# A change to a kernel

A Trainium2 kernel in Tile. Each change is traced through the code before it is run; then its result is given, and at the end why.

## The inputs

From the reference program:

~~~python
kernel_name = 'mk_conv_preact_d4_conv_nchw64_d9e0af'
~~~

The reference program's inputs, by name, type and shape:

~~~text
x: float32 [16, 64, 128, 128]
L0_conv_conv_w: float32 [64, 64]
L2_conv_W: float32 [64, 64, 3, 3]
L2_conv_b: float32 [64]
L3_conv_w_bin: float32 [64, 64, 3, 3]
L3_conv_w1x1: float32 [64, 64, 1, 1]
L3_conv_b1x1: float32 [64]
L3_conv_gamma: float32 [64]
L3_conv_beta: float32 [64]
~~~

## The kernel

This version passes the check below.

~~~python
from contextlib import ExitStack
import numpy as np
import concourse.bass as bass
import concourse.tile as tile
from concourse import mybir
from concourse._compat import with_exitstack
F32 = mybir.dt.float32
AF = mybir.ActivationFunctionType
ALU = mybir.AluOpType
AX = mybir.AxisListType
B, C, H, W = 16, 64, 128, 128
P = 128
HW = H * W
HH = H // 2
NP = H // 2
R = 8
NS = HH // R
EARLY = 3
CP = 4
GN_EPS = 1e-5
BN_EPS = 1e-5
TO_SLOTS = [(0, 0, 1, 0), (0, 1, 0, 0), (0, 1, 1, 1), (1, 0, 0, 1), (1, 0, 1, 2), (1, 1, 0, 2)]
TO_PAIRS = [(0, 0, 0, 1), (0, 0, 1, 0), (0, 1, 0, 0), (1, 0, 1, 2), (1, 1, 0, 2), (1, 1, 1, 1)]
PLANE = NP * W
def single(table, n):
    for o in range(2):
        planes = [i for m, i, half, _ in table if (m, half) == (n, o)]
        if len(planes) == 1:
            return o, planes[0]
NAMES = [("I", P), ("same", P), ("hsame", P), ("gavg", P), ("gmean", P), ("bnavg", P), ("Id", C), ("q", 1),
         ("keep0", 1), ("keep1", 1), ("lower", 1), ("upper", 1)]
AT = {}
K_END = 0
for _n, _w in NAMES:
    AT[_n] = (K_END, K_END + _w)
    K_END += _w
class InOrder:
    def __init__(self, tc, engine):
        self.tc, self.engine = tc, engine
    def __getattr__(self, name):
        call = getattr(self.engine, name)
        def ordered(*args, **kwargs):
            return self.tc.keep_in_program_order(call(*args, **kwargs))
        return ordered
def constants():
    k = np.zeros((P, K_END), np.float32)
    p = np.arange(P)
    ch = p % C
    def put(name, a):
        k[:, AT[name][0]:AT[name][1]] = a
    same = ch[:, None] == ch[None, :]
    pair = ch[:, None] // 2 == ch[None, :] // 2
    put("I", np.eye(P))
    put("same", same)
    put("hsame", 0.5 * same)
    put("gavg", 0.25 * pair)
    put("gmean", pair / (2.0 * HW))
    put("bnavg", (ch[:, None] == (p // 2)[None, :]) / (B * HW))
    put("Id", ch[:, None] == np.arange(C)[None, :])
    put("q", 0.25)
    put("keep0", (~((ch >= C // 4) & (ch < C // 2)))[:, None])
    put("keep1", (~(ch < C // 4))[:, None])
    put("lower", (p < C)[:, None])
    put("upper", (p >= C)[:, None])
    return k
@with_exitstack
def tile_kernel(ctx: ExitStack, tc: tile.TileContext, x, cw_h, w2_t, b2, wbin_t, w1_t, b1, gamma, beta, consts, out):
    nc = tc.nc
    pe, dve, act, sp, pool = (InOrder(tc, e) for e in (nc.tensor, nc.vector, nc.scalar, nc.sync, nc.gpsimd))
    PSUM = bass.MemoryType.PSUM
    cpool = ctx.enter_context(tc.tile_pool(name="cpool", bufs=1))
    dram = ctx.enter_context(tc.tile_pool(name="dram", bufs=1, space=bass.MemoryType.DRAM))
    small = ctx.enter_context(tc.tile_pool(name="small", bufs=4))
    kc = cpool.tile([P, K_END], F32, name="kc")
    nc.sync.dma_start(kc, consts)
    def k(name):
        return kc[:, AT[name][0]:AT[name][1]]
    def load_const(src, shape, name):
        t = cpool.tile(shape, F32, name=name)
        nc.sync.dma_start(t, src)
        return t
    cwh = load_const(cw_h, [P, C], "cwh")
    b2_sb = load_const(b2, [P, 1], "b2_sb")
    b1_sb = load_const(b1, [P, 1], "b1_sb")
    gamma_sb = load_const(gamma, [P, 1], "gamma_sb")
    beta_sb = load_const(beta, [P, 1], "beta_sb")
    bn_sum = cpool.tile([P, B * NS], F32, name="bn_sum")
    bn_sq = cpool.tile([P, B * NS], F32, name="bn_sq")
    x2_d = [dram.tile([W + 2 * C * PLANE + W], F32, name=f"x2_d{b}") for b in range(B)]
    x3_d = [dram.tile([C * HW], F32, name=f"x3_d{b}") for b in range(B)]
    y_d = [dram.tile([C * HW], F32, name=f"y_d{b}") for b in range(B)]
    def flat(ap):
        return ap.rearrange("p j w -> p (j w)")
    def halves(d, h, r0, n):
        v = d[0:C * HW].rearrange("(c r) -> c r", r=HW)
        return v[:, (h * HH + r0) * W:(h * HH + r0 + n) * W]
    def pairs(d, s):
        return d.rearrange("(c j s w) -> c j s w", j=NP, s=2, w=W)[:, :, s, :]
    def planes(d, shift=0):
        return d[W + shift:W + shift + 2 * C * PLANE].rearrange("(p j w) -> p j w", j=NP, w=W)
    with ExitStack() as ph:
        wpool = ph.enter_context(tc.tile_pool(name="wpool", bufs=1))
        xin = ph.enter_context(tc.tile_pool(name="xin", bufs=2))
        work = ph.enter_context(tc.tile_pool(name="work", bufs=2))
        ring = ph.enter_context(tc.tile_pool(name="ring", bufs=2))
        stp = ph.enter_context(tc.tile_pool(name="stp", bufs=2))
        ps_two = ph.enter_context(tc.tile_pool(name="ps_two", bufs=2, space=PSUM))
        ps_one = ph.enter_context(tc.tile_pool(name="ps_one", bufs=1, space=PSUM))
        ps_po = ph.enter_context(tc.tile_pool(name="ps_po", bufs=1, space=PSUM))
        ps_g = ph.enter_context(tc.tile_pool(name="ps_g", bufs=1, space=PSUM))
        ps_sm = ph.enter_context(tc.tile_pool(name="ps_sm", bufs=1, space=PSUM))
        def sv(name, n=1):
            return small.tile([P, n], F32, tag=name, name=name)
        bank = ps_sm.tile([P, 512], F32, name="bank")
        turn = [0]
        def sm(n, rows=P):
            if n > 8:
                return bank[0:rows, P:P + n]
            turn[0] = (turn[0] + 1) % 16
            return bank[0:rows, 8 * turn[0]:8 * turn[0] + n]
        xw = wpool.tile([P, W // 2, C + 1, 2], F32, name="xw")
        nc.gpsimd.memset(xw[:, :, C, :], 1.0)
        xh = wpool.tile([P, 3, R + 2, W + 2], F32, name="xh")
        nc.gpsimd.memset(xh, 0.0)
        junk = wpool.tile([P, R * W], mybir.dt.bfloat16, name="junk")
        wbd = wpool.tile([P, P], F32, name="wbd")
        nc.gpsimd.memset(wbd, 0.0)
        w2 = wpool.tile([P, 3, 3, P], F32, name="w2")
        w3 = wpool.tile([P, 3, 3, P], F32, name="w3")
        nc.gpsimd.memset(w2, 0.0)
        nc.gpsimd.memset(w3, 0.0)
        for slot, i, o, ky in TO_SLOTS:
            nc.scalar.dma_start(w2[i * C:(i + 1) * C, slot, :, o * C:(o + 1) * C], w2_t[:, ky])
        w0 = wpool.tile([P, P], F32, name="w0")
        nc.gpsimd.memset(w0, 0.0)
        wb = work.tile([P, R + 1, W + 2], F32, tag="u", name="wb")
        wb = flat(wb)[0:C, 0:9 * C].rearrange("p (y x c) -> p y x c", y=3, x=3)
        w1 = work.tile([P, R, W + 2], F32, tag="e", name="w1", bufs=1)[0:C, 0, 0:C]
        nc.scalar.dma_start(wb, wbin_t)
        nc.scalar.dma_start(w1, w1_t)
        for ky in range(3):
            pw = sm(3 * C, rows=C).rearrange("p (k c) -> p k c", k=3)
            for kx in range(3):
                nc.tensor.matmul(pw[:, kx, :], wb[:, ky, kx, :], w1, start=True, stop=True)
            for slot, i, o, kk in TO_PAIRS:
                if kk == ky:
                    nc.vector.tensor_copy(w3[i * C:(i + 1) * C, slot, :, o * C:(o + 1) * C], pw)
        packed = {}
        for name, w, table in (("pk2", w2, TO_SLOTS), ("pk3", w3, TO_PAIRS)):
            nc.vector.tensor_add(w[:, 2], w[:, 0], w[:, 1])
            packed[name] = wpool.tile([P, 2, C], F32, name=name)
            for n in range(2):
                o, i = single(table, n)
                for kx, half in ((1, i), (0, 1 - i)):
                    nc.vector.tensor_copy(
                        packed[name][half * C:(half + 1) * C, n], w[i * C:(i + 1) * C, n, kx, o * C:(o + 1) * C]
                    )
        diffs, twins = {}, {}
        for name in ("d2", "d3"):
            diffs[name] = wpool.tile([P, 2, CP, W + 2], F32, name=name)
            nc.gpsimd.memset(diffs[name], 0.0)
            twins[name] = wpool.tile([P, 2, CP, W + 2], F32, name=f"q{name}")
            nc.gpsimd.memset(twins[name], 0.0)
        chains = []
        def tick():
            for c in list(chains):
                if next(c, chains) is chains:
                    chains.remove(c)
        def rstd(mE, eps):
            me = sv("me", 2)
            dve.tensor_copy(me, mE)
            nv = sv("nv")
            dve.scalar_tensor_tensor(nv, me[:, 0:1], me[:, 0:1], me[:, 1:2], op0=ALU.mult, op1=ALU.subtract)
            var = sv("var")
            dve.tensor_scalar(var, nv, -1.0, eps, op0=ALU.mult, op1=ALU.add)
            yield
            sd = sv("sd")
            act.activation(sd, var, AF.Sqrt)
            yield
            r0 = sv("r0")
            dve.reciprocal(r0, sd)
            e = sv("e")
            dve.scalar_tensor_tensor(e, var, r0, r0, op0=ALU.mult, op1=ALU.mult)
            dve.tensor_scalar(e, e, -0.5, 1.5, op0=ALU.mult, op1=ALU.add)
            r = sv("r")
            dve.tensor_mul(r, r0, e)
            return r, me[:, 0:1]
        def coefficients(st, avg, put):
            s2 = sv("s2", 2)
            dve.tensor_reduce(s2, st, axis=AX.X, op=ALU.add)
            pm = sm(2)
            pe.matmul(pm, k(avg), s2, start=True, stop=True)
            yield
            r, mean = yield from rstd(pm, GN_EPS)
            co = sv("co", 2)
            dve.tensor_copy(co[:, 0:1], r)
            dve.scalar_tensor_tensor(co[:, 1:2], mean, -1.0, r, op0=ALU.mult, op1=ALU.mult)
            put(co)
        lead = {}
        def gram_chain(b, pg):
            gs = stp.tile([P, C + 1], F32, tag="gs", name=f"gs_{b}", bufs=1)
            dve.tensor_copy(gs, pg)
            gd = sm(C + 1)
            pe.matmul(gd, k("same"), gs, start=True, stop=True)
            yield
            g = stp.tile([P, C + 1], F32, tag="g", name=f"g_{b}", bufs=1)
            dve.tensor_scalar_mul(g, gd, 1.0 / HW)
            mu = g[:, C:C + 1]
            st = sv("st0", 2)
            dve.tensor_copy(st[:, 0:1], mu)
            junk0 = stp.tile([P, C], F32, tag="junk0", name=f"junk0_{b}", bufs=1)
            dve.scalar_tensor_tensor(
                junk0, g[:, 0:C], 1.0, k("Id"), op0=ALU.mult, op1=ALU.mult, accum_out=st[:, 1:2]
            )
            pm = sm(2)
            pe.matmul(pm, k("gavg"), st, start=True, stop=True)
            yield
            r, mean = yield from rstd(pm, GN_EPS)
            vv = sv("vv", 5)
            dve.tensor_scalar_mul(vv[:, 0:1], mu, -1.0)
            dve.tensor_sub(vv[:, 1:2], mu, mean)
            dve.tensor_copy(vv[:, 2:3], mu)
            dve.tensor_sub(vv[:, 3:4], mu, mean)
            dve.tensor_scalar_mul(vv[:, 4:5], mean, -1.0)
            pr = sm(2 * P, rows=2)
            pe.matmul(pr[:, 0:P], vv[:, 0:2], k("hsame"), start=True, stop=True)
            pe.matmul(pr[:, P:2 * P], vv[:, 2:4], k("hsame"), start=True, stop=True)
            yield
            rw = stp.tile([2, 2 * P], F32, tag="rw", name=f"rw_{b}", bufs=1)
            dve.tensor_copy(rw, pr)
            yield
            pc = sm(C)
            pe.matmul(pc, rw[:, 0:P], rw[:, P:P + C], start=True, stop=True)
            yield
            cs = stp.tile([P, 2, C], F32, tag="cs", name=f"cs_{b}", bufs=1)
            for s in range(2):
                dve.tensor_add(cs[:, s, :], pc, g[:, 0:C])
            rc = stp.tile([P, C], F32, tag="rc", name=f"rc_{b}", bufs=1)
            dve.tensor_scalar(rc, cwh, r, 0.5, op0=ALU.mult, op1=ALU.mult)
            csf = cs.rearrange("p s c -> p (s c)")
            pq = sm(C)
            pe.matmul(pq, csf, rc, start=True, stop=True)
            yield
            r2 = sv("r2")
            dve.tensor_mul(r2, r, r)
            for s in range(2):
                rows = slice(s * C, (s + 1) * C)
                dve.tensor_scalar_mul(wbd[rows, rows], pq[rows], r2[rows])
            ad = stp.tile([P, C], F32, tag="ad", name=f"ad_{b}", bufs=1)
            dve.scalar_tensor_tensor(ad, pq, r2, k("Id"), op0=ALU.mult, op1=ALU.add)
            abd = stp.tile([P, P], F32, tag="abd", name=f"abd_{b}", bufs=EARLY + 3)
            dve.tensor_add(abd, wbd, k("I"))
            yield
            pd = sm(C + 3)
            pe.matmul(pd[:, 0:C], csf, ad, start=True, stop=True)
            pe.matmul(pd[:, C:C + 2], abd, vv[:, 2:4], start=True, stop=True)
            pe.matmul(pd[:, C + 2:C + 3], wbd, vv[:, 4:5], start=True, stop=True)
            yield
            pp = stp.tile([P, 2, C], F32, tag="pp", name=f"pp_{b}", bufs=1)
            for s in range(2):
                dve.tensor_mul(pp[:, s, :], pd[:, 0:C], ad)
            av = sv("av", 3)
            dve.tensor_copy(av, pd[:, C:C + 3])
            pk = sm(1)
            pe.matmul(pk, pp.rearrange("p s c -> p (s c)"), k("q"), start=True, stop=True)
            yield
            bias = sv("bias")
            dve.tensor_copy(bias, av[:, 2:3])
            st1 = sv("st1", 2)
            dve.tensor_add(st1[:, 0:1], av[:, 0:1], bias)
            t = sv("t1")
            dve.scalar_tensor_tensor(t, av[:, 1:2], av[:, 1:2], pk, op0=ALU.mult, op1=ALU.subtract)
            dve.scalar_tensor_tensor(
                st1[:, 1:2], st1[:, 0:1], st1[:, 0:1], t, op0=ALU.mult, op1=ALU.subtract
            )
            pm = sm(2)
            pe.matmul(pm, k("gavg"), st1, start=True, stop=True)
            yield
            r, mean = yield from rstd(pm, GN_EPS)
            co = stp.tile([P, 4], F32, tag="co1", name=f"co1_{b}", bufs=EARLY + 3)
            dve.tensor_copy(co[:, 0:1], r)
            dve.tensor_sub(co[:, 1:2], bias, mean)
            dve.tensor_mul(co[:, 1:2], co[:, 1:2], r)
            dve.reciprocal(co[:, 2:3], r)
            dve.tensor_copy(co[:, 3:4], mean)
            lead[b] = abd, co
        class Gram:
            first, last = 0, NS + 1
            def __init__(self, b):
                self.b, self.xr, self.w = b, {}, 0
            def at(self, i, q):
                b = self.b
                CG = C // 8
                if i < NS:
                    if q == 0 and i != 1:
                        for m in range(i + (1 if i == 2 else 2) if i else 0, min(i + 3, NS)):
                            t = xin.tile([P, CG, W], F32, tag="xr", name=f"xr_{b}_{m}", bufs=3)
                            sp.dma_start(t, x[b].rearrange("c h w -> h c w")[:, m * CG:(m + 1) * CG, :])
                            self.xr[m] = t
                    if q == 3 and i > 0:
                        for m in (0, 1) if i == 1 else (i,):
                            act.copy(
                                xw[:, :, m * CG:(m + 1) * CG, :].rearrange("p w c t -> p c w t"),
                                self.xr.pop(m).rearrange("p c (w t) -> p c w t", t=2),
                            )
                    return
                n = 4 * (i - NS) + q
                if n == 0:
                    self.pg = ps_g.tile([P, CP, W], F32, tag="g", name=f"pg_{b}")[:, 0, 0:C + 1]
                for _ in range(22 if n < 4 else 20 if n < 6 else 0):
                    w = self.w
                    s = w % 2
                    pe.matmul(
                        self.pg[s * C:(s + 1) * C, :], xw[:, w // 2, 0:C, s], xw[:, w // 2, :, s],
                        start=(w < 2), stop=(w >= W - 2),
                    )
                    self.w += 1
                if n == 6:
                    chains.append(gram_chain(b, self.pg))
        lo, hi = slice(0, C), slice(C, P)
        def cols(o):
            return slice(o * C, (o + 1) * C)
        coefs2, coefs3 = {}, {}
        class Front:
            first, last = -3, NS
            def __init__(self, b):
                self.b, self.xs, self.po, self.x2 = b, {}, {}, {}
                self.st = stp.tile([P, 2, NS], F32, tag="st2", name=f"st2_{b}")
            def chunk(self, i):
                return xh[:, (self.b * NS + i) % 3]
            def normalized(self, dst, src, rows=slice(0, P)):
                act.activation(dst, src, AF.Identity, bias=self.co[rows, 1:2], scale=self.co[rows, 0:1])
            def load(self, i):
                b = self.b
                t = xin.tile([P, R, W], F32, tag="x", name=f"x_{b}_{i}")
                for h in range(2):
                    sp.dma_start(flat(t[h * C:(h + 1) * C]), halves(x[b].rearrange("c h w -> (c h w)"), h, i * R, R))
                self.xs[i] = t
            def mix(self, i, g):
                po = ps_po.tile([P, CP, W], F32, tag="po", name=f"po_{self.b}_{i}_{g}")
                for o in (0, 1) if g == 0 else (1, 0):
                    pe.matmul(
                        po[cols(o)], self.abd[:, cols(o)], self.xs[i][:, g * CP:(g + 1) * CP, :], start=True, stop=True
                    )
                self.po[i, g] = po
            def prepare(self, i, g):
                po = self.po[i, g]
                self.normalized(self.chunk(i)[:, 1 + g * CP:1 + (g + 1) * CP, 1:1 + W], po)
                if g == 0 and i > 0:
                    self.normalized(self.chunk(i - 1)[:, R + 1, 1:1 + W], po[:, 0, :])
                if g == 1 and i + 1 < NS:
                    self.normalized(self.chunk(i + 1)[:, 0, 1:1 + W], po[:, CP - 1, :])
            def at(self, i, q):
                b = self.b
                if q == 0:
                    if i == -3:
                        self.xe = xin.tile([P, W], F32, tag="xe", name=f"xe_{b}", bufs=1)
                        sp.dma_start(self.xe[lo], x[b][:, HH, :])
                        sp.dma_start(self.xe[hi], x[b][:, HH - 1, :])
                        sp.dma_start(x2_d[b][0:W].rearrange("(p w) -> p w", p=1), w0[0:1, 0:W])
                    if i + 3 < NS:
                        self.load(i + 3)
                    if -1 <= i < NS - 1:
                        self.prepare(i + 1, 1)
                    if 1 <= i:
                        self.store(i - 1)
                        act.activation(
                            junk.rearrange("p (j w) -> p j w", w=W), self.x2.pop(i - 1), AF.Square,
                            accum_out=self.st[:, 1, i - 1:i],
                        )
                    if i == NS:
                        chains.append(coefficients(self.st, "gmean", lambda co: coefs2.update({b: co})))
                if q == 1 and -2 <= i < NS - 2:
                    if i == -2:
                        self.abd, self.co = lead.pop(b)
                        self.pe = ps_g.tile([P, CP, W], F32, tag="g", name=f"pe_{b}")[:, 0, :]
                        pe.matmul(self.pe, self.abd, self.xe, start=True, stop=True)
                    self.mix(i + 2, 0)
                if q == 2:
                    if i == -2:
                        nc.gpsimd.memset(self.chunk(0)[lo, 0, :], 0.0)
                        self.normalized(self.chunk(0)[hi, 0, 1:1 + W], self.pe[hi], hi)
                        self.pel = small.tile([P, W], F32, tag="pel", name=f"pel_{b}", bufs=1)
                        self.normalized(self.pel[lo], self.pe[lo], lo)
                    if i == NS - 2:
                        nc.gpsimd.memset(self.chunk(NS - 1)[hi, R + 1, :], 0.0)
                        act.copy(self.chunk(NS - 1)[lo, R + 1, 1:1 + W], self.pel[lo])
                if 0 <= i < NS:
                    self.sobel(i, q)
                if q == 2 and -2 <= i < NS - 2:
                    self.prepare(i + 2, 0)
                if q == 3 and -2 <= i < NS - 2:
                    self.mix(i + 2, 1)
                    self.xs.pop(i + 2)
            def sobel(self, i, q):
                b = self.b
                v = self.chunk(i)
                if q == 0:
                    self.u = work.tile([P, R + 1, W + 2], F32, tag="u", name=f"u_{b}_{i}")
                    self.e = work.tile([P, R, W + 2], F32, tag="e", name=f"e_{b}_{i}", bufs=1)
                    dve.scalar_tensor_tensor(
                        self.u, v[:, 1:R + 2, :], 3.0, v[:, 0:R + 1, :], op0=ALU.mult, op1=ALU.add
                    )
                    dve.tensor_sub(self.e, v[:, 2:R + 2, :], v[:, 0:R, :])
                h, p = self.u[:, 0:R, :], self.e[:, :, 0:W + 1]
                gx, gy = h[:, :, 0:W], p[:, :, 0:W]
                if q == 1:
                    dve.scalar_tensor_tensor(h, h, 3.0, self.u[:, 1:R + 1, :], op0=ALU.mult, op1=ALU.add)
                    dve.scalar_tensor_tensor(p, self.e[:, :, 1:W + 2], 3.0, p, op0=ALU.mult, op1=ALU.add)
                    dve.tensor_sub(gx, h[:, :, 2:W + 2], gx)
                if q == 2:
                    act.activation(gx, gx, AF.Abs)
                    dve.scalar_tensor_tensor(gy, gy, 3.0, p[:, :, 1:W + 1], op0=ALU.mult, op1=ALU.add)
                if q == 3:
                    act.activation(gy, gy, AF.Abs)
                    x2 = gx
                    dve.scalar_tensor_tensor(
                        x2, v[:, 1:1 + R, 1:1 + W], self.co[:, 2:3], gx, op0=ALU.mult, op1=ALU.add
                    )
                    dve.scalar_tensor_tensor(
                        x2, gy, self.co[:, 3:4], x2, op0=ALU.add, op1=ALU.add, accum_out=self.st[:, 0, i:i + 1]
                    )
                    self.x2[i] = x2
            def store(self, i):
                d = planes(x2_d[self.b]).rearrange("(c s) j w -> c s j w", s=2)
                for h in range(2):
                    for s in range(2):
                        j0 = (h * HH + i * R) // 2
                        sp.dma_start(
                            d[:, s, j0:j0 + R // 2, :],
                            self.x2[i][h * C:(h + 1) * C].rearrange("p (j s) w -> p s j w", s=2)[:, s],
                        )
        def by_parity(t):
            v = t[:, 0:R, :].rearrange("p (j s) w -> p s j w", s=2)
            return v[:, 0], v[:, 1]
        def difference(d, t, n=R):
            even, odd = by_parity(t)
            after = t[:, 1:R + 1, :].rearrange("p (j s) w -> p s j w", s=2)[:, 1]
            m = n // 2
            dve.tensor_sub(d[:, 0, 0:m, 1:1 + W], even[:, 0:m], odd[:, 0:m])
            dve.tensor_sub(d[:, 1, 0:m, 1:1 + W], after[:, 0:m], odd[:, 0:m])
        def taps(o, p, wts, srcs, pad=0):
            made = []
            for kx in (1, 0, 2):
                o0, o1 = (0, W) if kx == 1 else (1, W) if kx == 0 else (0, W - 1)
                for wt, src in zip(wts, srcs):
                    made.append((
                        p[cols(o), :, o0:o1], wt[:, kx, cols(o)], src[:, :, o0 + kx - 1 + pad:o1 + kx - 1 + pad]
                    ))
            return made
        def issue(halves, first=0):
            n = [0, 0]
            o = first
            while n[0] < len(halves[0]) or n[1] < len(halves[1]):
                if n[o] < len(halves[o]):
                    dst, wt, src = halves[o][n[o]]
                    n[o] += 1
                    pe.matmul(dst, wt, src, start=(n[o] == 1), stop=(n[o] == len(halves[o])))
                o = 1 - o
        def products(p, wts, srcs):
            issue([taps(o, p, wts, srcs) for o in range(2)])
        def shared(p, wt, t, m=CP):
            products(p[:, 0:m], [wt[:, 2]], [by_parity(t)[1][:, 0:m]])
        def own(p, n, table, wt, name, m=CP):
            d, q, pk = diffs[name][:, n, 0:m], twins[name][:, n, 0:m], packed[f"pk{name[1]}"][:, n]
            o, _ = single(table, n)
            some = [None, None]
            some[1 - o] = taps(1 - o, p[:, 0:m], [wt[:, n]], [d], 1)
            some[o] = [
                (p[cols(o), 0:m], pk, q[:, :, 1:1 + W]),
                (p[cols(o), 0:m, 0:W - 1], wt[:, n, 2, cols(o)], d[:, :, 2:1 + W]),
            ]
            issue(some, 1 - o)
        tiles3 = {}
        class Layer2:
            first, last = -2, NS
            def __init__(self, b):
                self.b, self.v, self.res, self.p = b, {}, {}, {}
                self.st = stp.tile([P, 2, NS], F32, tag="st3", name=f"st3_{b}")
                tiles3[b] = []
            def load(self, i):
                b = self.b
                t = ring.tile([P, R + 1, W], F32, tag="v2", name=f"v2_{b}_{i}", bufs=3)
                parts = [(i * R, 0, R + 1)] if i + 1 < NS else [(i * R, 0, R), (0, R, 1)]
                for c0, c1, shift in ((0, C // 4, 1), (C // 4, C // 2, -1), (C // 2, C, 0)):
                    src = planes(x2_d[b], shift).rearrange("(c s) j w -> s c j w", s=2)
                    for j, at, n in parts:
                        for s in range(2):
                            sp.dma_start(flat(t[s * C + c0:s * C + c1, at:at + n]), flat(src[s, c0:c1, j:j + n, :]))
                self.v[i] = t
            def load_residual(self, i):
                b = self.b
                t = ring.tile([P, R, W], F32, tag="xr2", name=f"xr2_{b}_{i}")
                src = planes(x2_d[b]).rearrange("(c s) j w -> c s j w", s=2)
                sp.dma_start(flat(t[hi]), flat(src[:, 1, i * R:(i + 1) * R, :]))
                parts = [(i * R + 1, 0, R)] if i + 1 < NS else [(i * R + 1, 0, R - 1), (0, R - 1, 1)]
                for j, at, n in parts:
                    sp.dma_start(flat(t[lo, at:at + n]), flat(src[:, 0, j:j + n, :]))
                self.res[i] = t
            def store(self, i):
                d, t = x3_d[self.b], tiles3[self.b][i]
                for s in range(2):
                    v = pairs(d, 1)[:, i * R:(i + 1) * R, :].rearrange("c (n s) w -> c s n w", s=2)
                    sp.dma_start(v[:, s], t[hi, s])
                for s in range(2):
                    j = i * R + 1 + s
                    m = CP if i + 1 < NS or s == 0 else CP - 1
                    if j + 2 * m <= NP:
                        v = pairs(d, 0)[:, j:j + 2 * m, :].rearrange("c (n s) w -> c s n w", s=2)[:, 0]
                    else:
                        v = pairs(d, 0)[:, j - 1:j - 1 + 2 * m, :].rearrange("c (n s) w -> c s n w", s=2)[:, 1]
                    sp.dma_start(v, t[lo, s, 0:m])
                if i + 1 == NS:
                    sp.dma_start(pairs(d, 0)[:, 0:1, :], t[lo, 1, CP - 1:CP])
            def twin(self):
                d, q = diffs["d2"], twins["d2"]
                for n in range(2):
                    _, i = single(TO_SLOTS, n)
                    pool.dma_start(flat(q[cols(i), n]), flat(d[cols(i), n]))
                    pool.dma_start(
                        flat(q[cols(1 - i), n])[:, 1:CP * (W + 2)], flat(d[cols(i), n])[:, 0:CP * (W + 2) - 1]
                    )
            def at(self, i, q):
                b = self.b
                closing = i + 1 == NS
                m = CP - 1 if closing else CP
                if q == 0:
                    if i + 2 < NS:
                        self.load(i + 2)
                    if 1 <= i:
                        x3 = tiles3[b][i - 1]
                        two = self.p.pop(i - 1)[0]
                        dve.scalar_tensor_tensor(
                            x3.rearrange("p s j w -> p (s j w)"), two.rearrange("p s j w -> p (s j w)"), 1.0,
                            x3.rearrange("p s j w -> p (s j w)"), op0=ALU.mult, op1=ALU.add,
                            accum_out=self.st[:, 0, i - 1:i],
                        )
                    if 0 <= i < NS:
                        difference(diffs["d2"], self.v[i], R if i + 1 < NS else R - 2)
                        self.twin()
                if q == 1:
                    if -1 <= i < NS - 1:
                        self.load_residual(i + 1)
                    if 1 <= i:
                        act.activation(
                            junk, tiles3[b][i - 1].rearrange("p s j w -> p (s j w)"), AF.Square,
                            accum_out=self.st[:, 1, i - 1:i],
                        )
                    if i == NS:
                        chains.append(coefficients(self.st, "gmean", lambda co: coefs3.update({b: co})))
                if q == 2:
                    if -1 <= i < NS - 1:
                        if i == -1:
                            self.co = coefs2.pop(b)
                        t = self.v[i + 1]
                        act.activation(t, t, AF.Identity, bias=self.co[:, 1:2], scale=self.co[:, 0:1])
                        act.mul(t[:, :, 0:1], t[:, :, 0:1], k("keep0"))
                        act.mul(t[:, :, W - 1:W], t[:, :, W - 1:W], k("keep1"))
                    if 0 <= i < NS:
                        t = self.v[i]
                        one = ps_one.tile([P, CP, W], F32, tag="one", name=f"one2_{b}_{i}")
                        two = ps_two.tile([P, 2, CP, W], F32, tag="two", name=f"two2_{b}_{i}")
                        self.p[i] = two, one
                        shared(one, w2, t, m)
                        if closing:
                            pe.matmul(one[:, m, :], w0, t[:, R, :], start=True, stop=True)
                        own(two[:, 0], 0, TO_SLOTS, w2, "d2", m)
                        if closing:
                            products(
                                two[:, 0, m:CP], [w2[:, 0], w2[:, 1]], [t[:, R - 2:R - 1, :], t[:, R - 1:R, :]]
                            )
                    if 1 <= i:
                        self.store(i - 1)
                if q == 3:
                    if 0 <= i < NS:
                        t = self.v.pop(i)
                        two, one = self.p[i]
                        own(two[:, 1], 1, TO_SLOTS, w2, "d2", m)
                        if closing:
                            p = two[:, 1, m:CP]
                            issue([taps(0, p, [w2[:, 1]], [t[:, R:R + 1, :]]), taps(1, p, [w2[:, 0]], [t[:, R - 1:R, :]])])
                        x3 = ring.tile([P, 2, CP, W], F32, tag="x3", name=f"x3_{b}_{i}", bufs=NS + 2)
                        tiles3[b].append(x3)
                        for s, res in enumerate(by_parity(self.res.pop(i))):
                            dve.scalar_tensor_tensor(x3[:, s], one, b2_sb, res, op0=ALU.add, op1=ALU.add)
        class Layer3:
            first, last = -1, NS
            def __init__(self, b):
                self.b, self.v, self.p, self.y = b, {}, {}, {}
            def prepare(self, i):
                b, tiles = self.b, tiles3[self.b]
                t = ring.tile([P, R + 1, W], F32, tag="v3", name=f"v3_{b}_{i}")
                self.v[i] = t
                def norm(dst, src, co):
                    act.activation(dst, src, AF.Identity, bias=co[:, 1:2], scale=co[:, 0:1])
                if i == 0:
                    self.co = coefs3.pop(b)
                    self.edge = {}
                    for half in ("lower", "upper"):
                        self.edge[half] = sv(f"edge_{half}", 2)
                        dve.tensor_scalar_mul(self.edge[half], self.co, k(half))
                    norm(t[:, 0, :], tiles[NS - 1][:, 1, CP - 1, :], self.edge["lower"])
                else:
                    norm(t[:, 0, :], tiles[i - 1][:, 1, CP - 1, :], self.co)
                v = t[:, 1:R + 1, :].rearrange("p (n s) w -> p s n w", s=2)
                norm(v[:, 0], tiles[i][:, 0], self.co)
                m = CP if i + 1 < NS else CP - 1
                norm(v[:, 1, 0:m], tiles[i][:, 1, 0:m], self.co)
                if m < CP:
                    norm(t[:, R, :], tiles[i][:, 1, m, :], self.edge["upper"])
            def twin(self):
                d, q = diffs["d3"], twins["d3"]
                for n in range(2):
                    _, i = single(TO_PAIRS, n)
                    act.copy(q[cols(i), n, :, 1:1 + W], d[cols(i), n, :, 1:1 + W])
                    act.copy(q[cols(1 - i), n, :, 2:2 + W], d[cols(i), n, :, 1:1 + W])
            def at(self, i, q):
                b = self.b
                n = b * NS + i
                if q == 0 and 0 <= i < NS:
                    t = self.v[i]
                    one = ps_one.tile([P, CP, W], F32, tag="one", name=f"one3_{b}_{i}")
                    two = ps_two.tile([P, 2, CP, W], F32, tag="two", name=f"two3_{b}_{i}")
                    self.p[i] = two, one
                    shared(one, w3, t)
                    own(two[:, 0], 0, TO_PAIRS, w3, "d3")
                if q == 1:
                    if 0 <= i < NS:
                        two, one = self.p[i]
                        own(two[:, 1], 1, TO_PAIRS, w3, "d3")
                        self.v.pop(i)
                        self.c = ring.tile([P, CP * W], F32, tag="c3", name=f"c3_{b}_{i}", bufs=1)
                        act.activation(self.c, flat(one), AF.Identity, bias=b1_sb)
                    if i + 1 < NS:
                        self.prepare(i + 1)
                    if 1 <= i:
                        y = self.y.pop(i - 1)
                        for s in range(2):
                            for z in range(2):
                                v = pairs(y_d[b], s)[:, (i - 1) * R:i * R, :].rearrange("c (n z) w -> c z n w", z=2)
                                sp.dma_start(v[:, z], y[s * C:(s + 1) * C, z])
                if q == 2:
                    if 0 <= i < NS:
                        y = ring.tile([P, 2, CP, W], F32, tag="y", name=f"y_{b}_{i}")
                        self.y[i] = y
                        two = self.p.pop(i)[0].rearrange("p s j w -> p s (j w)")
                        dve.scalar_tensor_tensor(
                            y.rearrange("p s j w -> p s (j w)"), two, 1.0,
                            self.c.unsqueeze(1).to_broadcast([P, 2, CP * W]),
                            op0=ALU.mult, op1=ALU.add, accum_out=bn_sum[:, n:n + 1],
                        )
                    if i + 1 < NS:
                        difference(diffs["d3"], self.v[i + 1])
                if q == 3:
                    if i + 1 < NS:
                        self.twin()
                    if 0 <= i < NS:
                        act.activation(
                            junk, self.y[i].rearrange("p s j w -> p (s j w)"), AF.Square,
                            accum_out=bn_sq[:, n:n + 1],
                        )
        starts = ((Layer3, 36), (Layer2, 26), (Front, 15))
        live = {}
        def run(stage, b, i, q):
            if 0 <= b < B and stage.first <= i <= stage.last:
                if (stage, b) not in live:
                    live[stage, b] = stage(b)
                live[stage, b].at(i, q)
        pace = {}
        at = 0
        for b in range(B):
            half = 1 <= b <= 2 * EARLY
            pace[b] = at, 2 if half else 1
            at += NS // 2 if half else NS if b else NS + 2
        for step in range(8 * (B - 1) + 36 + NS + 1):
            for q in range(4):
                for stage, at in starts:
                    for b in range(B):
                        run(stage, b, step - at - NS * b, q)
                for b in range(B):
                    at, n = pace[b]
                    for m in range(n):
                        v = 4 * n * (step - at) + n * q + m
                        run(Gram, b, v // 4, v % 4)
                tick()
        while chains:
            tick()
    ps_sm = ctx.enter_context(tc.tile_pool(name="ps_bn", bufs=1, space=PSUM))
    mv = cpool.tile([P, 2], F32, name="mv")
    dve.tensor_reduce(mv[:, 0:1], bn_sum, axis=AX.X, op=ALU.add)
    dve.tensor_reduce(mv[:, 1:2], bn_sq, axis=AX.X, op=ALU.add)
    pm = ps_sm.tile([P, 2], F32, name="pm_bn")
    pe.matmul(pm, k("bnavg"), mv, start=True, stop=True)
    me = cpool.tile([P, 2], F32, name="me_bn")
    dve.tensor_copy(me, pm)
    var = cpool.tile([P, 1], F32, name="var_bn")
    dve.scalar_tensor_tensor(var, me[:, 0:1], me[:, 0:1], me[:, 1:2], op0=ALU.mult, op1=ALU.subtract)
    dve.tensor_scalar(var, var, -1.0, BN_EPS, op0=ALU.mult, op1=ALU.add)
    sd = cpool.tile([P, 1], F32, name="sd_bn")
    act.activation(sd, var, AF.Sqrt)
    r0 = cpool.tile([P, 1], F32, name="r0_bn")
    dve.reciprocal(r0, sd)
    e = cpool.tile([P, 1], F32, name="e_bn")
    dve.scalar_tensor_tensor(e, var, r0, r0, op0=ALU.mult, op1=ALU.mult)
    dve.tensor_scalar(e, e, -0.5, 1.5, op0=ALU.mult, op1=ALU.add)
    sc = cpool.tile([P, 1], F32, name="sc")
    dve.tensor_mul(sc, r0, e)
    dve.tensor_mul(sc, sc, gamma_sb)
    sh = cpool.tile([P, 1], F32, name="sh")
    dve.tensor_mul(sh, me[:, 0:1], sc)
    dve.tensor_sub(sh, beta_sb, sh)
    io = ctx.enter_context(tc.tile_pool(name="io", bufs=6))
    N = 16 * W
    NQ = HH * W // N
    parts = [(b, q) for b in range(B) for q in range(NQ)]
    loaded = {}
    def whole(d, q):
        return d.rearrange("(p n) -> p n", p=P)[:, q * N:(q + 1) * N]
    def fetch(n):
        if n < len(parts):
            b, q = parts[n]
            yt = io.tile([P, N], F32, tag="yt", name=f"yt_{b}_{q}")
            sp.dma_start(yt, whole(y_d[b], q))
            rt = io.tile([P, N], F32, tag="rt", name=f"rt_{b}_{q}")
            sp.dma_start(rt, whole(x3_d[b], q))
            loaded[n] = yt, rt
    for n in range(4):
        fetch(n)
    for n, (b, q) in enumerate(parts):
        fetch(n + 4)
        yt, rt = loaded.pop(n)
        act.activation(yt, yt, AF.Relu, bias=sh, scale=sc)
        dve.scalar_tensor_tensor(rt, yt, 255.0, rt, op0=ALU.min, op1=ALU.add)
        sp.dma_start(whole(out[b].rearrange("c h w -> (c h w)"), q), rt)
def kernel(x, L0_conv_conv_w, L2_conv_W, L2_conv_b, L3_conv_w_bin, L3_conv_w1x1, L3_conv_b1x1, L3_conv_gamma,
           L3_conv_beta):
    import concourse.bacc as bacc
    from concourse.bass_utils import run_bass_kernel_spmd
    def laid(a):
        return np.ascontiguousarray(a)
    def both(a):
        return laid(np.tile(np.asarray(a).reshape(C, -1), (2, 1)))
    def twice(a):
        return laid(np.repeat(np.asarray(a).reshape(C, -1), 2, axis=0))
    given = {
        "x": laid(x),
        "cw_h": both(np.asarray(L0_conv_conv_w).T),
        "w2_t": laid(np.asarray(L2_conv_W).transpose(1, 2, 3, 0)),
        "b2": both(L2_conv_b),
        "wbin_t": laid(np.asarray(L3_conv_w_bin).transpose(0, 2, 3, 1)),
        "w1_t": laid(np.asarray(L3_conv_w1x1).reshape(C, C).T),
        "b1": both(L3_conv_b1x1),
        "gamma": twice(L3_conv_gamma),
        "beta": twice(L3_conv_beta),
        "consts": constants(),
    }
    nc = bacc.Bacc("TRN2", target_bir_lowering=False, num_devices=1)
    args = {
        n: nc.dram_tensor(f"in_{n}", a.shape, mybir.dt.from_np(a.dtype), kind="ExternalInput").ap()
        for n, a in given.items()
    }
    out = nc.dram_tensor("out_0", (B, C, H, W), F32, kind="ExternalOutput").ap()
    with tile.TileContext(nc) as tc:
        tile_kernel(tc, **args, out=out)
    res = run_bass_kernel_spmd(nc, [{f"in_{n}": a for n, a in given.items()}], core_ids=[0])
    return res.results[0]["out_0"]
~~~

## The check

Each version is built for the chip and then run in the instruction-level simulator with its race detector on. The run must end, and the outputs must be finite and agree with the reference within bounds. A version can fail by a data race, a semaphore race, a deadlock, NaN or inf, wrong values, a read of memory that it has not written, or a refusal by the build. The simulator fills memory that was never written with NaN and refuses most reads of bytes that still belong to an earlier tile. Tile gives a tile its slot at its first write; tiles of one tag take their slots in the order in which the code first writes them, while other ready work may be reordered; a deadlock over slots is found when the kernel is built.

## Change 1, to the kernel above

~~~diff
--- before.py
+++ after.py
@@ -111,6 +111,13 @@
         ps_sm = ph.enter_context(tc.tile_pool(name="ps_sm", bufs=1, space=PSUM))
         def sv(name, n=1):
             return small.tile([P, n], F32, tag=name, name=name)
+        def cols(o):
+            return slice(o * C, (o + 1) * C)
+        last = [1]
+        def small_product(dst, wt, src):
+            for o in (1 - last[0], last[0]):
+                pe.matmul(dst[cols(o)], wt[:, cols(o)], src, start=True, stop=True)
+            last[0] = o
         bank = ps_sm.tile([P, 512], F32, name="bank")
         turn = [0]
         def sm(n, rows=P):
@@ -173,7 +180,6 @@
             dve.scalar_tensor_tensor(nv, me[:, 0:1], me[:, 0:1], me[:, 1:2], op0=ALU.mult, op1=ALU.subtract)
             var = sv("var")
             dve.tensor_scalar(var, nv, -1.0, eps, op0=ALU.mult, op1=ALU.add)
-            yield
             sd = sv("sd")
             act.activation(sd, var, AF.Sqrt)
             yield
@@ -185,11 +191,12 @@
             r = sv("r")
             dve.tensor_mul(r, r0, e)
             return r, me[:, 0:1]
-        def coefficients(st, avg, put):
+        def coefficients(st, put):
             s2 = sv("s2", 2)
             dve.tensor_reduce(s2, st, axis=AX.X, op=ALU.add)
+            yield
             pm = sm(2)
-            pe.matmul(pm, k(avg), s2, start=True, stop=True)
+            small_product(pm, k("gmean"), s2)
             yield
             r, mean = yield from rstd(pm, GN_EPS)
             co = sv("co", 2)
@@ -200,8 +207,10 @@
         def gram_chain(b, pg):
             gs = stp.tile([P, C + 1], F32, tag="gs", name=f"gs_{b}", bufs=1)
             dve.tensor_copy(gs, pg)
+            if b > 1:
+                yield
             gd = sm(C + 1)
-            pe.matmul(gd, k("same"), gs, start=True, stop=True)
+            small_product(gd, k("same"), gs)
             yield
             g = stp.tile([P, C + 1], F32, tag="g", name=f"g_{b}", bufs=1)
             dve.tensor_scalar_mul(g, gd, 1.0 / HW)
@@ -212,8 +221,10 @@
             dve.scalar_tensor_tensor(
                 junk0, g[:, 0:C], 1.0, k("Id"), op0=ALU.mult, op1=ALU.mult, accum_out=st[:, 1:2]
             )
+            if b > 1:
+                yield
             pm = sm(2)
-            pe.matmul(pm, k("gavg"), st, start=True, stop=True)
+            small_product(pm, k("gavg"), st)
             yield
             r, mean = yield from rstd(pm, GN_EPS)
             vv = sv("vv", 5)
@@ -222,13 +233,16 @@
             dve.tensor_copy(vv[:, 2:3], mu)
             dve.tensor_sub(vv[:, 3:4], mu, mean)
             dve.tensor_scalar_mul(vv[:, 4:5], mean, -1.0)
+            if b > 1:
+                yield
             pr = sm(2 * P, rows=2)
             pe.matmul(pr[:, 0:P], vv[:, 0:2], k("hsame"), start=True, stop=True)
             pe.matmul(pr[:, P:2 * P], vv[:, 2:4], k("hsame"), start=True, stop=True)
             yield
             rw = stp.tile([2, 2 * P], F32, tag="rw", name=f"rw_{b}", bufs=1)
             dve.tensor_copy(rw, pr)
-            yield
+            if b > 1:
+                yield
             pc = sm(C)
             pe.matmul(pc, rw[:, 0:P], rw[:, P:P + C], start=True, stop=True)
             yield
@@ -238,8 +252,10 @@
             rc = stp.tile([P, C], F32, tag="rc", name=f"rc_{b}", bufs=1)
             dve.tensor_scalar(rc, cwh, r, 0.5, op0=ALU.mult, op1=ALU.mult)
             csf = cs.rearrange("p s c -> p (s c)")
+            if b > 1:
+                yield
             pq = sm(C)
-            pe.matmul(pq, csf, rc, start=True, stop=True)
+            small_product(pq, csf, rc)
             yield
             r2 = sv("r2")
             dve.tensor_mul(r2, r, r)
@@ -250,19 +266,22 @@
             dve.scalar_tensor_tensor(ad, pq, r2, k("Id"), op0=ALU.mult, op1=ALU.add)
             abd = stp.tile([P, P], F32, tag="abd", name=f"abd_{b}", bufs=EARLY + 3)
             dve.tensor_add(abd, wbd, k("I"))
-            yield
+            if b > 1:
+                yield
             pd = sm(C + 3)
-            pe.matmul(pd[:, 0:C], csf, ad, start=True, stop=True)
-            pe.matmul(pd[:, C:C + 2], abd, vv[:, 2:4], start=True, stop=True)
-            pe.matmul(pd[:, C + 2:C + 3], wbd, vv[:, 4:5], start=True, stop=True)
+            small_product(pd[:, 0:C], csf, ad)
+            small_product(pd[:, C:C + 2], abd, vv[:, 2:4])
+            small_product(pd[:, C + 2:C + 3], wbd, vv[:, 4:5])
             yield
             pp = stp.tile([P, 2, C], F32, tag="pp", name=f"pp_{b}", bufs=1)
             for s in range(2):
                 dve.tensor_mul(pp[:, s, :], pd[:, 0:C], ad)
             av = sv("av", 3)
             dve.tensor_copy(av, pd[:, C:C + 3])
+            if b > 1:
+                yield
             pk = sm(1)
-            pe.matmul(pk, pp.rearrange("p s c -> p (s c)"), k("q"), start=True, stop=True)
+            small_product(pk, pp.rearrange("p s c -> p (s c)"), k("q"))
             yield
             bias = sv("bias")
             dve.tensor_copy(bias, av[:, 2:3])
@@ -273,8 +292,10 @@
             dve.scalar_tensor_tensor(
                 st1[:, 1:2], st1[:, 0:1], st1[:, 0:1], t, op0=ALU.mult, op1=ALU.subtract
             )
+            if b > 1:
+                yield
             pm = sm(2)
-            pe.matmul(pm, k("gavg"), st1, start=True, stop=True)
+            small_product(pm, k("gavg"), st1)
             yield
             r, mean = yield from rstd(pm, GN_EPS)
             co = stp.tile([P, 4], F32, tag="co1", name=f"co1_{b}", bufs=EARLY + 3)
@@ -314,12 +335,11 @@
                         self.pg[s * C:(s + 1) * C, :], xw[:, w // 2, 0:C, s], xw[:, w // 2, :, s],
                         start=(w < 2), stop=(w >= W - 2),
                     )
+                    last[0] = s
                     self.w += 1
                 if n == 6:
                     chains.append(gram_chain(b, self.pg))
         lo, hi = slice(0, C), slice(C, P)
-        def cols(o):
-            return slice(o * C, (o + 1) * C)
         coefs2, coefs3 = {}, {}
         class Front:
             first, last = -3, NS
@@ -338,10 +358,7 @@
                 self.xs[i] = t
             def mix(self, i, g):
                 po = ps_po.tile([P, CP, W], F32, tag="po", name=f"po_{self.b}_{i}_{g}")
-                for o in (0, 1) if g == 0 else (1, 0):
-                    pe.matmul(
-                        po[cols(o)], self.abd[:, cols(o)], self.xs[i][:, g * CP:(g + 1) * CP, :], start=True, stop=True
-                    )
+                small_product(po, self.abd, self.xs[i][:, g * CP:(g + 1) * CP, :])
                 self.po[i, g] = po
             def prepare(self, i, g):
                 po = self.po[i, g]
@@ -369,12 +386,12 @@
                             accum_out=self.st[:, 1, i - 1:i],
                         )
                     if i == NS:
-                        chains.append(coefficients(self.st, "gmean", lambda co: coefs2.update({b: co})))
+                        chains.append(coefficients(self.st, lambda co: coefs2.update({b: co})))
                 if q == 1 and -2 <= i < NS - 2:
                     if i == -2:
                         self.abd, self.co = lead.pop(b)
                         self.pe = ps_g.tile([P, CP, W], F32, tag="g", name=f"pe_{b}")[:, 0, :]
-                        pe.matmul(self.pe, self.abd, self.xe, start=True, stop=True)
+                        small_product(self.pe, self.abd, self.xe)
                     self.mix(i + 2, 0)
                 if q == 2:
                     if i == -2:
@@ -448,15 +465,16 @@
                         p[cols(o), :, o0:o1], wt[:, kx, cols(o)], src[:, :, o0 + kx - 1 + pad:o1 + kx - 1 + pad]
                     ))
             return made
-        def issue(halves, first=0):
+        def issue(halves):
             n = [0, 0]
-            o = first
             while n[0] < len(halves[0]) or n[1] < len(halves[1]):
-                if n[o] < len(halves[o]):
-                    dst, wt, src = halves[o][n[o]]
-                    n[o] += 1
-                    pe.matmul(dst, wt, src, start=(n[o] == 1), stop=(n[o] == len(halves[o])))
-                o = 1 - o
+                o = 1 - last[0]
+                if n[o] == len(halves[o]):
+                    o = last[0]
+                dst, wt, src = halves[o][n[o]]
+                n[o] += 1
+                pe.matmul(dst, wt, src, start=(n[o] == 1), stop=(n[o] == len(halves[o])))
+                last[0] = o
         def products(p, wts, srcs):
             issue([taps(o, p, wts, srcs) for o in range(2)])
         def shared(p, wt, t, m=CP):
@@ -470,7 +488,7 @@
                 (p[cols(o), 0:m], pk, q[:, :, 1:1 + W]),
                 (p[cols(o), 0:m, 0:W - 1], wt[:, n, 2, cols(o)], d[:, :, 2:1 + W]),
             ]
-            issue(some, 1 - o)
+            issue(some)
         tiles3 = {}
         class Layer2:
             first, last = -2, NS
@@ -547,7 +565,7 @@
                             accum_out=self.st[:, 1, i - 1:i],
                         )
                     if i == NS:
-                        chains.append(coefficients(self.st, "gmean", lambda co: coefs3.update({b: co})))
+                        chains.append(coefficients(self.st, lambda co: coefs3.update({b: co})))
                 if q == 2:
                     if -1 <= i < NS - 1:
                         if i == -1:
@@ -563,22 +581,22 @@
                         self.p[i] = two, one
                         shared(one, w2, t, m)
                         if closing:
-                            pe.matmul(one[:, m, :], w0, t[:, R, :], start=True, stop=True)
-                        own(two[:, 0], 0, TO_SLOTS, w2, "d2", m)
+                            small_product(one[:, m, :], w0, t[:, R, :])
+                        own(two[:, 1], 1, TO_SLOTS, w2, "d2", m)
                         if closing:
-                            products(
-                                two[:, 0, m:CP], [w2[:, 0], w2[:, 1]], [t[:, R - 2:R - 1, :], t[:, R - 1:R, :]]
-                            )
+                            p = two[:, 1, m:CP]
+                            issue([taps(0, p, [w2[:, 1]], [t[:, R:R + 1, :]]), taps(1, p, [w2[:, 0]], [t[:, R - 1:R, :]])])
                     if 1 <= i:
                         self.store(i - 1)
                 if q == 3:
                     if 0 <= i < NS:
                         t = self.v.pop(i)
                         two, one = self.p[i]
-                        own(two[:, 1], 1, TO_SLOTS, w2, "d2", m)
+                        own(two[:, 0], 0, TO_SLOTS, w2, "d2", m)
                         if closing:
-                            p = two[:, 1, m:CP]
-                            issue([taps(0, p, [w2[:, 1]], [t[:, R:R + 1, :]]), taps(1, p, [w2[:, 0]], [t[:, R - 1:R, :]])])
+                            products(
+                                two[:, 0, m:CP], [w2[:, 0], w2[:, 1]], [t[:, R - 2:R - 1, :], t[:, R - 1:R, :]]
+                            )
                         x3 = ring.tile([P, 2, CP, W], F32, tag="x3", name=f"x3_{b}_{i}", bufs=NS + 2)
                         tiles3[b].append(x3)
                         for s, res in enumerate(by_parity(self.res.pop(i))):
@@ -659,7 +677,7 @@
                             junk, self.y[i].rearrange("p s j w -> p (s j w)"), AF.Square,
                             accum_out=bn_sq[:, n:n + 1],
                         )
-        starts = ((Layer3, 36), (Layer2, 26), (Front, 15))
+        starts = ((Layer3, 35), (Layer2, 25), (Front, 15))
         live = {}
         def run(stage, b, i, q):
             if 0 <= b < B and stage.first <= i <= stage.last:
@@ -671,8 +689,8 @@
         for b in range(B):
             half = 1 <= b <= 2 * EARLY
             pace[b] = at, 2 if half else 1
-            at += NS // 2 if half else NS if b else NS + 2
-        for step in range(8 * (B - 1) + 36 + NS + 1):
+            at += (NS // 2 if half else NS) + {0: 4, 2 * EARLY: 2}.get(b, 0)
+        for step in range(8 * (B - 1) + 35 + NS + 1):
             for q in range(4):
                 for stage, at in starts:
                     for b in range(B):
~~~

### Trace

1. The hunks in order.
 - `small_product`, `last` and `cols` are added. A one-shot product becomes two 64-column matmuls into `dst[cols(o)]`.
 - `rstd` loses one yield. `coefficients` gains one before its matmul and hard-codes `gmean`.
 - `gram_chain` uses `small_product` and has yields that depend on `b > 1` (tags gs, g, cs, pp, abd; PSUM tile `bank`).
 - Gram records `last[0] = s`. `mix` and the `pe` product use the helper (tags po, g).
 - `issue` alternates from `last`.
 - Layer2 does `two[:, 1]` at q 2 and `two[:, 0]` at q 3, with the closing products swapped as well.
 - `starts` goes from 36/26/15 to 35/25/15. The Gram pace gets gaps of 4 and 2, and the step total drops by one.

2. Does `small_product` cover the full output? With `last[0] = 1` the tuple is (0, 1) and the final o is 1. With 0 it is (1, 0). Both halves of the 128 rows are written, and the weights `k("same")`, `csf`, `abd`, `wbd` and `w0` are all 128 columns wide. `pr` (2 rows) and `pc` keep plain matmuls. `cols` is defined before every use. Covered.

3. Does a `start=True` clear an open sum in `bank`? The Trainium skill's PSUM page says `first_mm` clears bits, not data, over a bank and the quadrants written. Each product in `bank` is a single matmul per half, so no partial sum is open there. In `issue`, half 0 writes partitions 0..63 and half 1 writes 64..127, which are separate quadrants. The `two[:, 0]` and `two[:, 1]` outputs are 4*128*4 = 2048 bytes each, so one bank each. The closing products into `two[:, 1, m:CP]` come after the `own` group of that bank has finished. No sum is cut.

4. Does `issue` end? When half o = 1 - last is exhausted, it takes `last[0]`. The while condition says one half still has entries, so the index is valid. `own` gives counts 3 and 2: the run is bounded.

5. Is `lead[b]` ready for Front at i = -2, q 1, step 13 + 8b?
 - Gram 0 reaches n = 6 at v = 38, step 9 q 2. Its chain has 11 ticks and ends at step 12 q 0, before step 13 q 1.
 - For b = 1, pace is (12, 2), v = 38 falls at step 16 q 3, and the chain ends at 19 q 1, before 21 q 1.
 - For b = 2, start is 16, the chain begins at 20 q 3 and has 19 ticks, ending at 25 q 1, before 29 q 1.
 - For b = 15, start is 102 and v = 38 at step 111 q 2, ending at 116 q 0, before 133.
 Ready in all of them.

6. Do overlapping chains deadlock on single-slot tags? Chain 2 spans 20 q 3 to 25 q 1 and chain 3 starts at 24 q 3. By then chain 2 has passed the reads of gs, g and rw and is near its last `pm`. Its wide `bank` area was read into `pp` and `av` earlier. `abd` has 6 slots; b = 6 is written near step 39, while b = 0's coefficients are last used at step 22. No cycle is seen.

7. The ps_g tag "g" has one slot.
 - Gram 2 holds it during step 20, and Front 1's `pe` takes it at 21 q 1.
 - Gram 7 starts at 38, so it holds the slot from step 46 q 0 to 47 q 2. Front 4's `pe` sits at 45 q 1 to q 2.
 The uses are disjoint in code order.

8. Are coefs2 and coefs3 ready with the earlier starts?
 - Front i = 8 is step 23 + 8b, q 0. `coefficients` takes ticks q 0, q 1, q 2, q 3. Layer2 pops at i = -1, q 2, step 24 + 8b.
 - Layer2 i = 8, q 1 is step 33 + 8b, so its chain ends at 34 q 0. Layer3 i = -1, q 1 is step 34 + 8b.
 Both pops find their key, the second by one quarter.

9. Does moving Layer2 to 25 put a DRAM load ahead of its store? Layer2 at i = -2, q 0 runs `self.load(i + 2)`, that is load(0), at step 23 + 8b. Front at i = 8, q 0 runs `self.store(i - 1)`, that is store(7), at the same step 23 + 8b. The loop `for stage, at in starts` visits Layer3, Layer2, Front, so load(0) is issued first in program order. Formerly load(0) fell at step 24.

10. Do their bytes meet? store(7) writes j0 = (h * 64 + 56) / 2, so planes rows j 28..31 for h = 0 and 60..63 for h = 1. load(0) takes `(0, 0, R + 1)`, rows j 0..8. With shift 0 or +1 it reaches at most the first element of j = 9, which earlier stores wrote. For channels 16..31 the shift is -1. The first element for plane p = 2c + s then lies at `W - 1 + p * PLANE`, which is column 127 of row j = 63 in plane p - 1. Planes 31..62 are hit, once each. Only store(7) with h = 1 writes row 63.

11. Does another line write those elements first? Each batch has its own `x2_d{b}`, in a bufs=1 pool. The one other write is `x2_d[b][0:W]` from `w0`, at offsets 0..127. Plane 31's last element is far beyond that. The elements are therefore unwritten when load(0) reads them. Dependencies follow program order, so store(7) is made to wait for the load, not the reverse.

12. Is the value masked harmlessly? It lands in `t[..., 0]` for channels 16..31. `act.activation(t, t, AF.Identity, ...)` processes it, then `act.mul(t[:, :, 0:1], t[:, :, 0:1], k("keep0"))` multiplies by 0. NaN times 0 stays NaN, so the mask, adequate for finite garbage, does not close this. It would then pass into `difference` and the matmuls.

13. The remaining Layer2 accesses: load(1) at step 24 follows store(7). load_residual(0) at step 24 does too. Layer2 to Layer3 spacing stays 10, so the x3 ring with 10 slots is unchanged. The swap of `two` halves reads the same `diffs` and twins before the next difference.

14. Weighing: schedule, slots and PSUM hold. The shifted load(0), already in batch 0 at step 23, is issued ahead of the only store of its wrap element. This is certain in every order that respects dependencies. The forecast is a read of DRAM bytes never written; NaN in later instructions is the consequence, and is the second choice if the transfer itself is not refused.

Verdict before the run: it reads memory that it has not written, or goes out of bounds (chance of passing: 5 in 100).

### Result

The version produced NaN or inf.

~~~text
NonfiniteError: x2_d0_77 has 16 nan elements, 0.08680555555555555%
~~~

## Trying a fix

Steps 9 to 11 found it. The 16 NaNs in `x2_d0_77` are the wrapped elements of channels 16..31 for one `s`; 0.0868% makes a [16, 9, 128] read. `load(0)` must follow `store(7)`; deferring it one quarter keeps `starts` at 25.

~~~diff
--- before.py
+++ after.py
@@ -544,5 +544,5 @@
                 m = CP - 1 if closing else CP
                 if q == 0:
-                    if i + 2 < NS:
+                    if -2 < i < NS - 2:
                         self.load(i + 2)
                     if 1 <= i:
@@ -560,4 +560,6 @@
                     if -1 <= i < NS - 1:
                         self.load_residual(i + 1)
+                    if i == -2:
+                        self.load(0)
                     if 1 <= i:
                         act.activation(
~~~

At step 23 + 8b the loop finishes q 0, with `store(7)`, before q 1 issues `load(0)`, so row 63 is written first. Use begins at step 24 + 8b, q 2. Tag v2 keeps its order, because `load(1)` comes at step 24, and its three slots suffice. The remaining risk is a fault elsewhere in the change, hidden by the NaN; the ps_g windows, chains and step total recount cleanly. Chance of passing: 88 in 100.

The patched version passed the check.

The run confirms that issuing `load(0)` at q 1 of step 23 + 8b clears the NaN and that the rest of the change passes; the patched version was not run on a chip. This cures the fault and keeps `(Layer2, 25)`. It gives up one quarter of lead for `load(0)`; later loads stay at q 0. Visiting Front before Layer2 in `starts` is another place, untried.

## Why change 1 failed

The deciding rule is the check's statement that the simulator fills memory that was never written with NaN. The code supplies the order: a load issued ahead of the store that fills its bytes does not wait for it. Before the change, 26 put `load(0)` at step 24 + 8b, one step after `store(7)`.

On a chip (not run) the bytes would be leftovers. `keep0` multiplies exactly column 0 of those channels by 0, so finite leftovers vanish, but NaN or infinity would survive.

The trace in hindsight. Steps 9 to 11 decided it, and they hold.

Step 14 expected NaN only in later instructions, as the consequence of the read; the message puts the NaN in the scratch itself, the source of the load. The step also ranked a refusal of the unwritten read first, a guess about how the check reports such a read. Step 12's doubt about masking was never reached by the run.

The chain timings in steps 5, 6 and 8 recount correctly, including the one-quarter margin of `coefs3`, and the patched version bears out that the rest of the schedule holds.

To carry over. When a stage's start offset is shortened, recompute the step, quarter and visiting order of its first DRAM load against the producer's last store, and include the single elements that a shifted view takes from the end of the neighbouring plane.
